# A change to a kernel

A Trainium2 kernel in raw Bass. Each change is traced through the code before it is run; then its result is given, and at the end why.

## The inputs

From the reference program:

~~~python
kernel_name = 'mk_cond_seq_d2_seqx_r4_5f8fd4'
~~~

The reference program's inputs, by name, type and shape:

~~~text
x: float32 [128, 64, 256]
cond_1024: float32 [128, 256]
mask_BxS_bk1: bool [128, 64]
L0_cond_qkv_w: float32 [768, 256]
L0_cond_qkv_b: float32 [768]
L0_cond_proj_w: float32 [256, 256]
L0_cond_proj_b: float32 [256]
L0_cond_fc1_w: float32 [1024, 256]
L0_cond_fc1_b: float32 [1024]
L0_cond_fc2_w: float32 [256, 1024]
L0_cond_fc2_b: float32 [256]
L0_cond_ada_w: float32 [1536, 256]
L0_cond_ada_b: float32 [1536]
L1_cond_W_ada: float32 [256, 256]
L1_cond_b_ada: float32 [256]
L1_cond_ln1_g: float32 [256]
L1_cond_ln1_b: float32 [256]
L1_cond_Wqkv: float32 [3072, 256]
L1_cond_qn_g: float32 [64]
L1_cond_qn_b: float32 [64]
L1_cond_kn_g: float32 [64]
L1_cond_kn_b: float32 [64]
L1_cond_Wout: float32 [256, 1024]
L1_cond_mlp_g: float32 [256]
L1_cond_mlp_b: float32 [256]
L1_cond_Wgate: float32 [8, 256]
L1_cond_fc1s: float32 [8, 1024, 256]
L1_cond_b1s: float32 [8, 1024]
L1_cond_fc2s: float32 [8, 256, 1024]
L1_cond_b2s: float32 [8, 256]
~~~

## The kernel

This version passes the check below. Parts that the changes do not touch are left out, as marked.

~~~python
import numpy as np
import concourse.bass as bass
from concourse import mybir
from contextlib import ExitStack
F32 = mybir.dt.float32
BF16 = mybir.dt.bfloat16
I32 = mybir.dt.int32
U32 = mybir.dt.uint32
U8 = mybir.dt.uint8
F32R = mybir.dt.float32r
ALU = mybir.AluOpType
ACT = mybir.ActivationFunctionType
AX = mybir.AxisListType.X
P = 128
B, S, D = 128, 64, 256
TOK = B * S
NT = TOK // P
DC = D // P
H = 16
# ... lines 20 to 90 left out
    last = n - before - (n - before - first) % by
# ... lines 92 to 98 left out
def later(t):
    return not isinstance(t, int) or t > 0
# ... lines 101 to 103 left out
    return tensor.matmul(to, w_hi, x_hi, start=False, stop=stop)
def split_sum(tensor, to, w_hi, w_lo, x_hi, x_lo, start, stop):
    tensor.matmul(to, w_lo, x_hi, start=start, stop=False, skip_group_check=True)
    tensor.matmul(to, w_hi, x_lo, start=False, stop=False, skip_group_check=True)
    return tensor.matmul(to, w_hi, x_hi, start=False, stop=stop, skip_group_check=True)
class Mem:
    def __init__(self, nc, ctx):
        self.nc, self.ctx, self.sems = nc, ctx, []
    def sb(self, name, shape, dt=F32):
        return self.ctx.enter_context(self.nc.sbuf_tensor(name, shape, dt))
    def ps(self, name, cols):
        return self.ctx.enter_context(self.nc.psum_tensor(name, [P, cols], F32))
    def sem(self, name):
        self.sems.append(self.nc.alloc_semaphore(name))
        return self.sems[-1]
    def clear(self):
        self.nc.all_engine_barrier()
        self.nc.clear_and_free_semaphores(self.sems)
        self.nc.all_engine_barrier()
def attention0_phase(nc, a, g):
    with ExitStack() as ctx:
        m = Mem(nc, ctx)
        VB = 4
        T2 = 2 * P
        HV = HD0 + 1
        xhat = [m.sb(f"a0_xhat{q}", [P, D]) for q in range(2)]
        st = m.sb("a0_st", [P, 6])
        veps = m.sb("a0_veps", [P, 1])
        mv = [m.sb(f"a0_mv{q}", [P, 2]) for q in range(2)]
        rstd = [m.sb(f"a0_rstd{q}", [P, 1]) for q in range(2)]
        hT = m.sb("a0_hT", [P, DC, T2])
        h_hi, h_lo = (m.sb("a0_h_" + n, [P, 2, DC, T2], F32R) for n in ("hi", "lo"))
        qT = m.sb("a0_qT", [P, 2, DC, T2])
        kT = m.sb("a0_kT", [P, 2, DC, T2])
        kbd = m.sb("a0_kbd", [P, DC, 4, P])
        late = m.sb("a0_late", [P, 4 * D * VB])
        pr = m.sb("a0_p", [P, VB, H, S])
        mx = m.sb("a0_mx", [P, H])
        rs = m.sb("a0_rs", [P, H])
        PT = late[:, 0:H * P].rearrange("p (n j q) -> p n j q", n=2, j=H // 2)
        o_sb = m.sb("a0_o", [P, D])
        o_hi, o_lo = (m.sb("a0_o_" + n, [P, DC, P], F32R) for n in ("hi", "lo"))
        wp_hi, wp_lo = (m.sb("a0_wp_" + n, [P, DC, D], F32R) for n in ("hi", "lo"))
        gt = m.sb("a0_gate", [P, D])
        tmps = m.sb("a0_tmp", [P, 2 * D])
        tmp, tmp1 = tmps[:, 0:D], tmps[:, D:2 * D]
        w1, w2 = late[:, H * P:].rearrange("p (c m) -> p c m", c=DC), g.w_stage
        vbB = o_sb[:, :].rearrange("p (c q) -> p c q", c=DC)
        pbB = m.sb("a0_pbB", [P, D])
# ... lines 153 to 159 stand in the diff
        adab = m.sb("a0_adab", [P, 4 * DC])
        bada1, ln1b, shb = (m.sb("a0_" + n, [P, DC]) for n in ("bada1", "ln1b", "shb"))
        parts = [(g.sh_a, 0, 0), (g.sc_a, 1, 0), (g.sh_m, 3, 1), (g.sc_m, 4, 1)]
        jobs = [(tab, k, c, n) for n, (tab, k, _) in enumerate(parts) for c in range(DC)]
        jobs += [(g.sh_1, None, c, 4) for c in range(DC)]
        FIRST = 2 * DC
        b_q, b_k, b_vx = (m.ps("a0_b" + n, 4 * P) for n in ("q", "k", "vx"))
# ... lines 167 to 174 stand in the diff
                 "w_in w_hi w_lo own_hi own_lo vb vb_mm pb").split()
        s = {n: m.sem("a0_" + n) for n in names}
        ident = g.cst[:, C_ID:C_ID + P]
        wqkv_hi, wqkv_lo = g.own_hi, g.own_lo
        FEW = 4
        with nc.Block() as block:
            @block.sync
            def _(sp):
                AHEAD = 14
                def load_x(t):
                    if not isinstance(t, int) or t > 2 * FEW:
                        sp.wait_ge(s["x_in"], 16 * (t - 2 * FEW))
                    sp.dma_start(g.X[:, t, :], a["x"][t]).then_inc(s["x_in"], 16)
                def load_gates(t):
                    if later(t):
                        sp.wait_ge(s["p2"], t)
                    for b in range(2):
                        sp.dma_start(gt[b * S:(b + 1) * S, :],
                                     g.gate_dram[bass.ds(2 * t + b, 1), 0:D].to_broadcast([S, D]))\
                            .then_inc(s["gate"], 16)
                sp.dma_start(cT, a["condT"]).then_inc(s["in_c"], 16)
                sp.dma_start(wada[:, :, 0:2 * D], a["ada_w"][:, :, 0:2 * D]).then_inc(s["in_wada"], 16)
                sp.dma_start(adab[:, :], a["ada_b"]).then_inc(s["in_b"], 16)
                sp.dma_start(g.X[:, 0:FEW, :], a["x"][0:FEW].rearrange("t p d -> p t d")).then_inc(s["in_x0"], 16)
                sp.dma_start(g.wqkv0, a["qkv0_w"]).then_inc(s["in_wqkv"], 16)
                sp.dma_start(g.cst, a["consts"]).then_inc(s["in_consts"], 16)
                sp.dma_start(g.wproj0, a["proj0_w"]).then_inc(s["in_wproj"], 16)
                sp.dma_start(g.qkb0, a["qk0_b"]).then_inc(s["in_qk"], 16)
                sp.dma_start(mask_rows[:, :], a["maskT"]).then_inc(s["in_mask"], 16)
                for b in range(2):
                    sp.dma_start(mask_keys[b * S:(b + 1) * S, :, :],
                                 a["mask"][b:b + 1].to_broadcast([S, NT, S])).then_inc(s["in_mask"], 16)
                sp.dma_start(g.X[:, FEW:2 * FEW, :], a["x"][FEW:2 * FEW].rearrange("t p d -> p t d"))\
                    .then_inc(s["in_x1"], 16)
                sp.dma_start(wada[:, :, 2 * D:], a["ada_w"][:, :, 2 * D:]).then_inc(s["in_wada_rest"], 16)
                sp.dma_start(wada1, a["ada1_w"]).then_inc(s["in_wada_rest"], 16)
                sp.dma_start(bada1[:, :], a["ada1_b"]).then_inc(s["in_b1"], 16)
                sp.dma_start(ln1b[:, :], a["ln1_b"]).then_inc(s["in_b1"], 16)
                for j, k in enumerate((2, 5)):
                    sp.dma_start(gbias[:, j * D:(j + 1) * D],
                                 a["ada_row"][:, k * D:(k + 1) * D].to_broadcast([P, D])).then_inc(s["in_b1"], 16)
                sp.dma_start(g.vb0, a["v0_b"]).then_inc(s["in_vb"], 16)
                sp.dma_start(g.pb0, a["proj0_row"].to_broadcast([P, D])).then_inc(s["in_vb"], 16)
# ... lines 218 to 224 stand in the diff
                sp.dma_start(w1[:, :, :], a["fc1_0_w"]).then_inc(s["w_in"], 16)
                sp.wait_ge(s["own_lo"], 2)
                sp.wait_ge(s["vb_mm"], 1)
                sp.dma_start(w2[:, :, :], a["fc2_0_w"]).then_inc(s["w_in"], 16)
                with sp.Fori(1, NT - AHEAD + 1) as t:
                    load_x(t + AHEAD - 1)
                    load_gates(t)
                with sp.Fori(NT - AHEAD + 1, NT) as t:
                    load_gates(t)
                sp.wait_ge(s["in_ln1g"], 16)
            @block.scalar
            def _(act):
                def step(i, has, turn):
                    def turned_out(n):
                        act.wait_ge(s["pT"], 2 * (i - 4) + n + 1)
                        nc.scalar.copy(PT[:, turn % 2, 4 * n:4 * n + 4, :].rearrange("p j q -> p (j q)"),
                                       b_pt[:, :]).then_inc(s["pT_out"], 1)
                    if has(-4):
                        if has(-6):
                            act.wait_ge(s["o"], i - 5)
                        turned_out(0)
                    if has(-6):
                        act.wait_ge(s["oT"], i - 5)
                        nc.scalar.copy(o_hi[:, :, :], b_pj[:, D:2 * D].rearrange("p (c q) -> p c q", c=DC))\
                            .then_inc(s["o_hi"], 1)
                    if has(-1):
                        act.wait_ge(s["v"], i)
                        if isinstance(i, int) and i == 1:
                            act.wait_ge(s["cleared"], 4)
                        if has(-5):
                            act.wait_ge(s["o"], i - 4)
                        for r in range(2):
                            for b in range(2):
                                last = nc.scalar.copy(
                                    g.vm[r * S:(r + 1) * S, (turn - 1) % VB, b, :, r * HV:r * HV + HD0],
                                    b_vx[b * S:(b + 1) * S, r * P:(r + 1) * P].rearrange("p (j d) -> p j d", d=HD0))
                        last.then_inc(s["vm"], 1)
                    if has(-3):
                        act.wait_ge(s["shifted"], i - 2)
                        pa = pr[:, (turn - 3) % VB, :, :]
                        nc.scalar.activation(pa, pa, ACT.Exp, scale=SCALE0).then_inc(s["exped"], 1)
                    if has(3):
                        act.wait_ge(s["xT"], i + 4)
                        if has(1):
                            act.wait_ge(s["h_lo"], i + 2)
                        for c in range(DC):
                            for b in range(2):
                                col = bass.ds(2 * (i + 3) + b, 1)
                                at = (turn + 3) % 2 * P + b * S
# ... lines 274 to 280 left out
                    if has(-6):
                        act.wait_ge(s["proj"], i - 5)
                        if isinstance(i, int) and i == 6:
# ... lines 284 to 286 left out
                        nc.scalar.copy(tmp[:, :], b_pj[:, 0:D]).then_inc(s["proj_out"], 1)
                    if has(0) and turn % 2 == 0:
# ... lines 289 to 291 left out
                        for c in range(DC):
                            last = nc.scalar.activation(kT[:, turn // 2 % 2, c, :], b_k[:, c * T2:(c + 1) * T2],
                                                        ACT.Identity, bias=g.qkb0[:, DC + c:DC + c + 1])
                        last.then_inc(s["k_out"], 2)
                    if has(0) and turn % 2 == 1:
# ... lines 297 to 299 left out
                        for c in range(DC):
                            last = nc.scalar.activation(qT[:, turn // 2 % 2, c, :], b_q[:, c * T2:(c + 1) * T2],
                                                        ACT.Identity, bias=g.qkb0[:, c:c + 1])
                        last.then_inc(s["q_out"], 2)
                    if isinstance(i, int) and i == -1:
# ... lines 305 to 307 left out
                    if isinstance(i, int) and i == NT + 2:
                        act.wait_ge(s["w_in"], 32)
                        nc.scalar.copy(g.w1_hi, w1[:, :, :]).then_inc(s["w_hi"], 1)
                    if isinstance(i, int) and i == NT + 3:
                        nc.scalar.copy(g.w2_hi, w2[:, :, :]).then_inc(s["w_hi"], 1)
                act.wait_ge(s["in_c"], 16)
                nc.scalar.activation(sT, cT, ACT.Silu).then_inc(s["silu"], 1)
                act.wait_ge(s["in_wqkv"], 16)
                nc.scalar.copy(wqkv_hi, g.wqkv0).then_inc(s["own_hi"], 1)
                act.wait_ge(s["table_out"], FIRST)
# ... lines 318 to 320 left out
            def _(pool):
                def step(i, has, turn):
                    if has(-7):
# ... lines 324 to 326 left out
                        if isinstance(i, int) and i == 7:
                            pool.wait_ge(s["pb"], 1)
                        nc.gpsimd.tensor_tensor(tmp1[:, :], tmp[:, :], pbB[:, :], ALU.add).then_inc(s["p1"], 1)
                        pool.wait_ge(s["p1"], i - 6)
                        pool.wait_ge(s["gate"], 32 * (i - 6))
                        nc.gpsimd.tensor_tensor(tmp1[:, :], tmp1[:, :], gt[:, :], ALU.mult).then_inc(s["p2"], 1)
                        pool.wait_ge(s["p2"], i - 6)
                        nc.gpsimd.tensor_tensor(g.X[:, i - 7, :], g.X[:, i - 7, :], tmp1[:, :], ALU.add)\
                            .then_inc(s["res"], 1)
                    if has(2):
                        at = slice(turn % 2 * P, (turn % 2 + 1) * P)
                        pair = (turn + 2) // 2 % 2
                        pool.wait_ge(s["h_hi"], i + 3)
                        nc.gpsimd.tensor_tensor(h_lo[:, pair, :, at], hT[:, :, at], h_hi[:, pair, :, at].bitcast(F32),
                                                ALU.subtract).then_inc(s["h_lo"], 1)
                    if has(5):
                        pool.wait_ge(s["eps"], i + 6)
                        if has(3):
                            pool.wait_ge(s["xhat"], i + 4)
                        q = (turn + 5) % 2
                        nc.gpsimd.tensor_tensor(rstd[q][:, :], veps[:, :], g.mhalf[:, 0:1], ALU.pow)\
                            .then_inc(s["rstd"], 1)
                    if has(-1):
                        pool.wait_ge(s["k_out"], i)
                        if isinstance(i, int) and i == 1:
                            pool.wait_ge(s["in_consts"], 16)
                            pool.wait_ge(s["hidden"], 8)
                        if has(-2):
                            pool.wait_ge(s["s"], i - 1)
                        toks = slice((turn - 1) % 2 * P, ((turn - 1) % 2 + 1) * P)
                        for c in range(DC):
                            last = nc.gpsimd.tensor_tensor(
                                kbd[:, c, :, :],
                                kT[:, (turn - 1) // 2 % 2, c, toks].unsqueeze(1).to_broadcast([P, 4, P]),
                                g.cst[:, C_QUAD:C_QUAD + 4].unsqueeze(2).to_broadcast([P, 4, P]), ALU.mult)
                        last.then_inc(s["kbd"], 1)
                    if isinstance(i, int) and i == 1:
                        pool.wait_ge(s["own_hi"], 2)
                        nc.gpsimd.tensor_tensor(wp_lo[:, :, :], g.wproj0, wp_hi[:, :, :].bitcast(F32), ALU.subtract)\
                            .then_inc(s["own_lo"], 1)
                nc.gpsimd.memset(g.mhalf[:, :], -0.5).then_inc(s["cleared"], 1)
                nc.gpsimd.memset(g.vm[:, :, :, :, :], 0.0).then_inc(s["cleared"], 1)
                for r in range(2):
                    pool.wait_ge(s["cleared"], r + 2)
                    at = r * HV + HD0
                    nc.gpsimd.memset(g.vm[r * S:(r + 1) * S, :, :, :, at:at + 1], 1.0).then_inc(s["cleared"], 1)
                pool.wait_ge(s["cleared"], 4)
                pipeline_by(VB, pool, step, NT, 5, 7)
            @block.vector
            def _(dve):
                def tables(first, end):
                    for n in range(first, end):
                        tab, k, c, q = jobs[n]
                        dve.wait_ge(s["table_mm"], n + 1)
# ... lines 381 to 390 stand in the diff
                def step(i, has, turn):
                    pa = pr[:, (turn - 2) % VB, :, :]
                    if has(-6):
                        dve.wait_ge(s["o_hi"], i - 5)
                        nc.vector.tensor_tensor(o_lo[:, :, :], b_pj[:, D:2 * D].rearrange("p (c q) -> p c q", c=DC),
                                                o_hi[:, :, :].bitcast(F32), ALU.subtract).then_inc(s["o_lo"], 1)
                    if has(-5):
                        dve.wait_ge(s["o"], i - 4)
                        heads = b_o[:, 0:H * HV].rearrange("p (h d) -> p h d", d=HV)
                        nc.vector.reciprocal(rs[:, :], heads[:, :, HD0]).then_inc(s["recip"], 1)
                        dve.wait_ge(s["recip"], i - 4)
                        if has(-6):
                            dve.wait_ge(s["oT"], i - 5)
                        nc.vector.tensor_tensor(o_sb[:, :].rearrange("p (h d) -> p h d", h=H), heads[:, :, 0:HD0],
                                                rs[:, :].unsqueeze(2).to_broadcast([P, H, HD0]), ALU.mult)\
                            .then_inc(s["normed"], 1)
                    if has(2):
                        at = slice(turn % 2 * P, (turn % 2 + 1) * P)
                        dve.wait_ge(s["hT"], i + 3)
                        if turn % 2 == 0 and has(-1):
                            dve.wait_ge(s["v"], i)
                        nc.vector.reduce_max(h_hi[:, (turn + 2) // 2 % 2, :, at], hT[:, :, at].unsqueeze(3), AX)\
                            .then_inc(s["h_hi"], 1)
                    if has(4):
                        dve.wait_ge(s["rstd"], i + 5)
                        if has(2):
                            dve.wait_ge(s["xT"], i + 3)
                        q = turn % 2
                        nc.vector.tensor_scalar(xhat[q][:, :], g.X[:, i + 4, :], mv[q][:, 0:1], rstd[q][:, 0:1],
                                                ALU.subtract, ALU.mult).then_inc(s["xhat"], 1)
                    if has(5):
                        if isinstance(i, int) and i + 5 < 2 * FEW:
                            dve.wait_ge(s["in_x0" if i + 5 < FEW else "in_x1"], 16)
                        else:
                            dve.wait_ge(s["x_in"], 16 * (i + 6 - 2 * FEW))
                        nc.vector.bn_stats(st[:, :], g.X[:, i + 5, :]).then_inc(s["stats"], 1)
                        if has(3):
                            dve.wait_ge(s["xhat"], i + 4)
                        dve.wait_ge(s["stats"], i + 6)
                        dve.sem_inc(s["dve_held"], 1)
                        nc.vector.bn_aggr(mv[(turn + 5) % 2][:, :], st[:, :]).then_inc(s["aggr"], 1)
                        dve.wait_ge(s["aggr"], i + 6)
                        if has(4):
# ... lines 434 to 439 stand in the diff
                        nc.vector.scalar_tensor_tensor(
                            scores, scores, g.mrow[:, bass.ds(i - 2, 1)],
                            g.hidden[:, i - 2, :].unsqueeze(1).to_broadcast([P, H, S]),
                            ALU.mult, ALU.add).then_inc(s["scored"], 1)
                        dve.wait_ge(s["scored"], i - 1)
                        nc.vector.reduce_max(mx[:, :], scores, AX).then_inc(s["maxed"], 1)
                        dve.wait_ge(s["maxed"], i - 1)
                        if has(-6):
                            dve.wait_ge(s["pT"], 2 * (i - 5))
                        nc.vector.tensor_tensor(pa, scores, mx[:, :].unsqueeze(2).to_broadcast([P, H, S]),
                                                ALU.subtract).then_inc(s["shifted"], 1)
                    if isinstance(i, int) and i == -4:
                        tables(0, FIRST)
                    if isinstance(i, int) and i == -3:
                        dve.wait_ge(s["own_hi"], 1)
                        nc.vector.tensor_tensor(wqkv_lo, g.wqkv0, wqkv_hi.bitcast(F32), ALU.subtract)\
                            .then_inc(s["own_lo"], 1)
                    if isinstance(i, int) and i == -2:
                        dve.wait_ge(s["in_mask"], 48)
                        nc.vector.tensor_scalar(g.mrow, mask_rows[:, :], 1.0, None, ALU.mult).then_inc(s["hide"], 1)
                        nc.vector.tensor_scalar(hide[:, :], mask_rows[:, :], -HIDE, None, ALU.mult)\
                            .then_inc(s["hide"], 1)
                        dve.wait_ge(s["hide"], 2)
                    if isinstance(i, int) and -1 <= i < 1:
                        for n in range(4 * (i + 1), 4 * (i + 2)):
                            part = slice(n * (NT // 8), (n + 1) * (NT // 8))
                            nc.vector.scalar_tensor_tensor(
# ... lines 467 to 487 stand in the diff
                        dve.wait_ge(s["w_hi"], 1)
                        nc.vector.tensor_tensor(g.w1_lo, w1[:, :, :], g.w1_hi.bitcast(F32), ALU.subtract)\
                            .then_inc(s["w_lo"], 1)
                pipeline_by(VB, dve, step, NT, 5, 6)
                dve.wait_ge(s["w_hi"], 2)
                nc.vector.tensor_tensor(g.w2_lo, w2[:, :, :], g.w2_hi.bitcast(F32), ALU.subtract)\
                    .then_inc(s["w_lo"], 1)
                dve.wait_ge(s["w_lo"], 2)
            @block.tensor
            def _(pe):
# ... lines 498 to 509 stand in the diff
                    pair = turn // 2 % 2
                    def turn_probs(n):
                        for k in range(4):
                            j = 4 * n + k
                            last = nc.tensor.transpose(
                                b_pt[:, k * P:(k + 1) * P],
                                pr[:, turn % VB, 2 * j:2 * j + 2, :].rearrange("p h k -> p (h k)"), ident)
                        last.then_inc(s["pT"], 1)
                    def product(to, off, done):
                        for n in range(DC):
                            cols = slice((off + n) * P, (off + n + 1) * P)
                            for kc in range(DC):
                                last = split_sum(nc.tensor, to[:, n * T2:(n + 1) * T2], wqkv_hi[:, kc, cols],
                                                 wqkv_lo[:, kc, cols], h_hi[:, pair, kc, :], h_lo[:, pair, kc, :],
                                                 n == 0 and kc == 0, kc == DC - 1)
                        last.then_inc(s[done], 2)
                    if has(-4):
                        pe.wait_ge(s["exped"], i - 3)
                        if has(-5):
                            pe.wait_ge(s["pT_out"], 2 * (i - 4))
                        turn_probs(0)
                    if has(-6):
                        pe.wait_ge(s["normed"], i - 5)
                        if has(-7):
                            pe.wait_ge(s["proj_out"], i - 6)
                        elif isinstance(i, int) and i == 6:
                            pe.wait_ge(s["pb"], 1)
                            pe.wait_ge(s["own_lo"], 2)
                        for c in range(DC):
                            last = nc.tensor.transpose(b_pj[:, D + c * P:D + (c + 1) * P],
                                                       o_sb[:, c * P:(c + 1) * P], ident)
                        last.then_inc(s["oT"], 1)
                    if has(-5):
# ... lines 543 to 548 stand in the diff
                                last = nc.tensor.matmul(b_o[toks, 2 * j * HV:2 * (j + 1) * HV],
                                                        PT[:, (turn - 5) % 2, j, toks],
                                                        g.vm[:, (turn - 5) % VB, b, j, :], start=True, stop=True)
                        last.then_inc(s["o"], 1)
                    if has(-4):
                        pe.wait_ge(s["pT_out"], 2 * (i - 4) + 1)
                        turn_probs(1)
                    if has(0) and turn % 2 == 0:
                        pe.wait_ge(s["h_lo"], i + 2)
                        if isinstance(i, int) and i == 0:
                            pe.wait_ge(s["own_lo"], 1)
                            pe.wait_ge(s["table_out"], FIRST)
                        if has(-2):
                            pe.wait_ge(s["k_out"], i)
                        product(b_k, DC, "k")
                    if has(0) and turn % 2 == 1:
                        if has(-2):
                            pe.wait_ge(s["q_out"], i - 1)
                        product(b_q, 0, "q")
                    if has(3):
                        pe.wait_ge(s["xhat"], i + 4)
                        if has(-1):
                            pe.wait_ge(s["vm"], i)
                        elif later(i + 3):
                            pe.wait_ge(s["hT"], i + 3)
                        for c in range(DC):
                            last = nc.tensor.transpose(b_vx[:, D + c * P:D + (c + 1) * P],
                                                       xhat[(turn + 3) % 2][:, c * P:(c + 1) * P], ident)
                        last.then_inc(s["xT"], 1)
# ... lines 578 to 585 stand in the diff
                        for c in range(DC):
                            for r in range(2):
                                feats = slice(r * S, (r + 1) * S)
                                for b in range(2):
                                    at = turn % 2 * P + b * S
                                    toks = slice(b * S, (b + 1) * S)
                                    last = nc.tensor.matmul(b_s[toks, r * 512 + c * 256:r * 512 + (c + 1) * 256],
                                                            qT[feats, (turn - 2) // 2 % 2, c, at:at + S],
                                                            kbd[feats, c, :, toks], start=True, stop=True)
                        last.then_inc(s["s"], 1)
                    if has(-6):
                        pe.wait_ge(s["o_lo"], i - 5)
                        for kc in range(DC):
                            last = split_product(nc.tensor, b_pj[:, 0:D], o_hi[:, kc, :], o_lo[:, kc, :],
                                                 wp_hi[:, kc, :], wp_lo[:, kc, :], kc == 0, kc == DC - 1)
                        last.then_inc(s["proj"], 1)
                    if has(0):
                        if has(3):
                            pe.wait_ge(s["hT"], i + 4)
                        elif has(-1):
                            pe.wait_ge(s["vm"], i)
                        toks = slice(turn % 2 * P, (turn % 2 + 1) * P)
                        for kc in range(DC):
                            last = split_product(nc.tensor, b_vx[:, 0:D], h_hi[:, pair, kc, toks], h_lo[:, pair, kc, toks],
# ... lines 610 to 626 stand in the diff
                        last.then_inc(s["vb_mm"], 1)
                pe.wait_ge(s["silu"], 1)
                pe.wait_ge(s["in_wada"], 16)
                tables(0, FIRST)
                pe.wait_ge(s["in_consts"], 16)
                pipeline_by(VB, pe, step, NT, 3, 6)
        m.clear()
def mlp0_phase(nc, a, g):
    with ExitStack() as ctx:
        m = Mem(nc, ctx)
        b1 = m.sb("m0_b1", [P, MC])
        b2 = m.sb("m0_b2", [P, D])
        xhat = m.sb("m0_xhat", [P, GT, D])
        st = m.sb("m0_st", [P, GT, 6])
        mv = m.sb("m0_mv", [P, GT, 2])
        veps = m.sb("m0_veps", [P, GT])
        rstd = m.sb("m0_rstd", [P, GT])
        hT = m.sb("m0_hT", [P, DC, GTOK])
        h_hi, h_lo = (m.sb("m0_h_" + n, [P, 2, DC, GTOK], F32R) for n in ("hi", "lo"))
        RING = 4
        LAG = 2
        uf = m.sb("m0_u", [P, RING, GTOK])
        u_hi, u_lo = (m.sb("m0_u_" + n, [P, RING, GTOK], F32R) for n in ("hi", "lo"))
        gt = m.sb("m0_gate", [P, GT, D])
        tmp = m.sb("m0_tmp", [P, 2, D])
        tmp2 = m.sb("m0_tmp2", [P, 2, D])
        wst = m.sb("wst", [P, DC, WQK])
        wsum = m.sb("wsum", [P, DC, WQK // HD1])
        wmean = m.sb("wmean", [P, DC, WQK // HD1])
        b_u = [m.ps(f"m0_bu{j}", GTOK) for j in range(2)]
        b_x = [m.ps(f"m0_bx{j}", GTOK) for j in range(DC)]
        b_y = [[m.ps(f"m0_by{p}{q}", 2 * D) for q in range(2)] for p in range(2)]
        names = ("b1 b2 gate stats aggr eps rstd xhat xT hT h_hi h_lo u gelu u_hi u_lo y p1 p2 res held "
                 "wst wsum wmean wcen wsplit").split()
        s = {n: m.sem("m0_" + n) for n in names}
        ident = g.cst[:, C_ID:C_ID + P]
        with nc.Block() as block:
            @block.sync
            def _(sp):
                sp.dma_start(b1[:, :], a["fc1_0_b"]).then_inc(s["b1"], 16)
                sp.dma_start(b2[:, :], a["fc2_0_row"].to_broadcast([P, D])).then_inc(s["b2"], 16)
                def load_gates(i):
                    if later(i):
                        sp.wait_ge(s["p2"], 2 * i)
                    for b in range(2):
                        rows = g.gate_dram[bass.ds(2 * GT * i, 2 * GT), D:2 * D]\
                            .rearrange("(t b) d -> b t d", b=2)
                        sp.dma_start(gt[b * S:(b + 1) * S, :, :], rows[b:b + 1].to_broadcast([S, GT, D]))\
                            .then_inc(s["gate"], 16)
# ... lines 676 to 732 left out
            def _(dve):
                def moments(i):
# ... lines 735 to 743 left out
                    nc.vector.tensor_scalar(veps[:, :], mv[:, :, 1], EPS0, None, ALU.add).then_inc(s["eps"], 1)
# ... lines 745 to 776 left out
                def add(i, p, q):
# ... lines 778 to 784 left out
                    nc.vector.tensor_tensor(tmp[:, :, :], b_y[p][q][:, :].rearrange("p (k d) -> p k d", k=2),
                                            b2[:, :].unsqueeze(1).to_broadcast([P, 2, D]), ALU.add)\
# ... lines 787 to 791 left out
                    nc.vector.tensor_tensor(g.X[:, tiles, :], g.X[:, tiles, :], tmp2[:, :, :], ALU.add)\
# ... lines 793 to 798 left out
                def step(i, has, turn):
                    for n in range(MC):
# ... lines 801 to 804 left out
                        if has(-1) and n in (2, 3):
                            add(i - 1, (turn - 1) % 2, n - 2)
# ... lines 807 to 863 left out
def attention1_phase(nc, a, out, g):
    with ExitStack() as ctx:
# ... lines 866 to 878 left out
        qT, kT = m.sb("a1_qT", [P, H // 2, P]), m.sb("a1_kT", [P, H // 2, P])
# ... lines 880 to 902 left out
        with nc.Block() as block:
# ... lines 904 to 915 left out
            def _(act):
                def step(i, has, turn):
# ... lines 918 to 964 left out
                    if has(0):
                        act.wait_ge(s["qkT"], i + 1)
                        nc.scalar.activation(qT[:, :, :].rearrange("p j t -> p (j t)"), b_qk[:, 0:V1], ACT.Identity,
# ... lines 968 to 993 left out
            def _(dve):
                def step(i, has):
# ... lines 996 to 1009 left out
                    def moments(n):
                        dve.wait_ge(s["red"], QG * i + n + 1)
                        nc.vector.tensor_scalar(vq[:, 8 * n:8 * n + 8], ss[:, 8 * n:8 * n + 8], 1.0 / HD1, EPS1,
                                                ALU.mult, ALU.add).then_inc(s["vq"], 1)
                    if has(0):
                        dve.wait_ge(s["xT"], i + 1)
                        for c in range(DC):
                            last = nc.vector.scalar_tensor_tensor(
# ... lines 1018 to 1021 left out
                                ALU.mult, ALU.add)
# ... lines 1023 to 1045 left out
                    if has(-2):
# ... lines 1047 to 1050 left out
                        nc.vector.tensor_tensor(xs[:, :], g.X[:, i - 2, :], b_b[0][:, 0:D], ALU.add)\
                            .then_inc(s["res"], 1)
                    if has(1):
                        dve.wait_ge(s["aggr"], i + 2)
                        nc.vector.tensor_scalar(veps[:, :], mv[:, 1:2], EPS1, None, ALU.add).then_inc(s["eps"], 1)
# ... lines 1056 to 1100 left out
            def _(pe):
                def step(i, has, turn):
                    def scores():
# ... lines 1104 to 1109 left out
                        for j in range(H // 2):
                            for r in range(2):
                                feats = slice(r * HD1, (r + 1) * HD1)
                                for b in range(2):
                                    toks = slice(b * S, (b + 1) * S)
                                    last = nc.tensor.matmul(b_a[toks, r * BK + j * S:r * BK + (j + 1) * S],
                                                            qT[feats, j, toks], kT[feats, j, toks],
# ... lines 1117 to 1125 left out
                    def turn_qk(first, end):
                        for n in range(first, end):
# ... lines 1128 to 1130 left out
                        if end == QG:
# ... lines 1132 to 1224 left out
def route_phase(nc, a, g):
    with ExitStack() as ctx:
# ... lines 1227 to 1263 left out
        names = ("max sub exp sum recip prob prob_t saved tr part key low_part count count_a counted digit base cand "
                 "masks scan pre off place turned slots ints lo hi hot_hi hot_lo tables pair pair_p lists tiles rows_out held "
# ... lines 1266 to 1278 left out
        with whole, nc.Block() as block:
# ... lines 1280 to 1290 left out
            def _(act):
                def table_part(kind, q):
# ... lines 1293 to 1298 left out
                    nc.scalar.activation(to, src.to_broadcast([P, NT // 2 // PARTS, R, 2]), ACT.Copy,
                                         scale=float(R) if kind == 1 else 1.0).then_inc(s["tables"], 1)
# ... lines 1301 to 1346 left out
            def _(dve):
# ... lines 1348 to 1364 left out
                for i in range(2 * STAGE):
# ... lines 1366 to 1371 left out
                    for c in range(2):
                        nc.vector.tensor_scalar(junk[:, c, :], x[:, :], now[:, c:c + 1], None,
                                                ALU.is_ge, ALU.add, accum_out=cnt[:, c:c + 1])\
# ... lines 1375 to 1377 left out
                    else:
                        nc.vector.scalar_tensor_tensor(base[:, :], cst[:, C_SIGN:C_SIGN + RADIX], now[:, 4:5],
                                                       row_of(i + 1), ALU.mult, ALU.add).then_inc(s["base"], 1)
# ... lines 1381 to 1393 left out
                    nc.vector.scalar_tensor_tensor(cand[:, :], step_of(i), dig[:, 0:1], base[:, :],
                                                   ALU.mult, ALU.add).then_inc(s["cand"], 1)
                    if i == STAGE - 1:
                        dve.wait_ge(s["cand"], STAGE)
                        dve.wait_ge(s["low_part"], 1)
                        nc.vector.scalar_tensor_tensor(key[:, :], hif[:, :], cand[:, 4:5], lof[:, :],
                                                       ALU.subtract, ALU.add).then_inc(s["key"], 1)
# ... lines 1401 to 1405 left out
                nc.vector.tensor_tensor_scan(inc_g[:, :], ones[:, :], gt[:, :], 0.0, ALU.mult, ALU.add)\
# ... lines 1407 to 1409 left out
                nc.vector.tensor_tensor_scan(inc_e[:, :], ones[:, :], eq[:, :], 0.0, ALU.mult, ALU.add)\
# ... lines 1411 to 1415 left out
                nc.vector.scalar_tensor_tensor(sg[:, :], inc_g[:, :], off[:, 0:1], gt[:, :], ALU.add, ALU.mult)\
# ... lines 1417 to 1421 left out
                nc.vector.scalar_tensor_tensor(se[:, :], inc_e[:, :], off[:, 1:2], eq[:, :], ALU.add, ALU.mult)\
                    .then_inc(s["place"], 1)
                dve.wait_ge(s["place"], 2)
                nc.vector.tensor_tensor(place[:, :], sg[:, :], se[:, :], ALU.add).then_inc(s["place"], 1)
                seen = b_t[:, :].rearrange("p (b e m) -> p b e m", b=4, e=E)
                dve.wait_ge(s["turned"], 1)
                nc.vector.tensor_scalar(slot[:, :, :].rearrange("p e (m b) -> p b e m", b=4), seen, -1.0, None, ALU.add)\
# ... lines 1429 to 1439 left out
                dve.wait_ge(s["tables"], 3 * PARTS)
# ... lines 1441 to 1443 left out
                for e in range(E + 2):
# ... lines 1445 to 1457 left out
                    if 1 <= e <= E:
                        j = e - 1
                        dve.wait_ge(s["tiles"], e)
                        for q in range(4):
                            cols = slice(SH * q, SH * (q + 1))
                            nc.vector.tensor_tensor(g.rows[R * q:R * (q + 1), j, :], tiles[:, cols],
                                                    b_l[j % 2][0:R, R + SH * q:R + SH * (q + 1)], ALU.add)\
# ... lines 1465 to 1504 left out
def experts_phase(nc, a, out, g):
    with ExitStack() as ctx:
# ... lines 1507 to 1536 left out
        with nc.Block() as block:
# ... lines 1538 to 1587 left out
            def _(pool):
                rows_of = g.tok_dram.rearrange("t p d -> (t p) d")
                out_rows = out.rearrange("t p d -> (t p) d")
                for i in range(-1, NI + 1):
# ... lines 1592 to 1615 left out
                    if 1 <= i:
# ... lines 1617 to 1621 left out
                        for k in range(GT):
# ... lines 1623 to 1626 left out
                            nc.gpsimd.indirect_dma_start(
                                out_rows, bass.IndirectOffsetOnAxis(g.rows[:, e, c:c + 1], 0),
                                ys[h][:, k, :], None, compute_op=ALU.add).then_inc(s[f"added{h}"], 16)
# ... lines 1630 to 1632 left out
            def _(dve):
# ... lines 1634 to 1643 left out
                def moments(i):
# ... lines 1645 to 1661 left out
                    nc.vector.tensor_scalar(veps[:, :], mv[:, :, 1], EPS1, None, ALU.add).then_inc(s["eps"], 1)
# ... lines 1663 to 1677 left out
                def weigh(i, q):
# ... lines 1679 to 1686 left out
                    nc.vector.tensor_tensor(tmp[:, :, :], b_y[i % 2][q][:, :].rearrange("p (k d) -> p k d", k=2),
                                            b2[:, e:e + 1, :].to_broadcast([P, 2, D]), ALU.add).then_inc(s["y1"], 1)
# ... lines 1689 to 1777 left out
def program(nc, a, out, phases=9):
    with ExitStack() as ctx:
# ... lines 1780 to 1783 left out
        g.sh_1 = m.sb("shift_1", [P, DC, B])
# ... lines 1785 to 1790 left out
        g.gate_dram = nc.dram_tensor("gates_of_rows", [B, 2 * D], F32, kind="Internal").ap()
        with ExitStack() as ctx0:
# ... lines 1793 to 1799 left out
            g.sh_m, g.sc_m = (m0.sb(n, [P, DC, B]) for n in ("shift_mlp", "scale_mlp"))
            with ExitStack() as ctx1:
                m1 = Mem(nc, ctx1)
                g.sh_a, g.sc_a = (m1.sb(n, [P, DC, B]) for n in ("shift_msa", "scale_msa"))
# ... lines 1804 to 1883 left out
def kernel(**inputs):
# ... lines 1885 to 1893 left out
    return r.results[0]["out"].reshape(B, S, D)
~~~

## The check

Each version is built for the chip and then run in the instruction-level simulator with its race detector on. The run must end, and the outputs must be finite and agree with the reference within bounds. A version can fail by a data race, a semaphore race, a deadlock, NaN or inf, wrong values, a read of memory that it has not written, or a refusal by the build. The simulator fills memory that was never written with NaN and refuses most reads of bytes that still belong to an earlier tile.

## Change 1, to the kernel above

~~~diff
--- before.py
+++ after.py
@@ -153,7 +153,7 @@
         wada = late[:, 0:DC * 6 * D].rearrange("p (c m) -> p c m", c=DC)
         wada1 = late[:, DC * 6 * D:DC * 7 * D].rearrange("p (c m) -> p c m", c=DC)
         gbias, gates = late[:, DC * 7 * D:DC * 8 * D], tmps
-        cT, sT = (qT[:, n, :, 0:B] for n in range(2))
+        cT, sT = qT[:, 0, :, 0:B], o_sb[:, :].rearrange("p (c b) -> p c b", c=DC)
         mask_keys = kbd[:, :, :, :].rearrange("p c j q -> p (c j q)").bitcast(U8).rearrange("p (t k) -> p t k", t=NT)
         mask_rows = m.sb("a0_mask_rows", [P, NT], U8)
         hide = m.sb("a0_hide", [P, NT])
@@ -167,8 +167,8 @@
         b_s = m.ps("a0_bs", H * S)
         b_pt = m.ps("a0_bpt", 4 * P)
         b_o, b_pj = m.ps("a0_bo", 4 * P), m.ps("a0_bpj", 2 * D)
-        banks = [b_pt, b_o, b_q, b_k]
-        table_bank = [banks[n] if n < FIRST else banks[n % 2] for n in range(len(jobs))]
+        table_at = [bank[:, 0:P] for bank in (b_pt, b_o, b_q, b_k)]
+        table_at += [b_pt[:, n * P:(n + 1) * P] for n in range(4)] + [b_pj[:, n * P:(n + 1) * P] for n in range(2)]
         names = ("in_c in_wada in_wada_rest in_b in_b1 in_x0 in_x1 in_wqkv in_wproj in_vb in_qk in_consts in_mask in_ln1g "
                  "silu table_mm table_out gate_mm gate_out gate_saved cleared hide hidden shb x_in stats aggr eps rstd xhat xT hT h_hi h_lo q k v q_out k_out kbd vm s scored maxed "
                  "shifted exped recip pT pT_out o normed oT o_hi o_lo proj proj_out p1 p2 res gate pe_held dve_held "
@@ -218,7 +218,7 @@
                 sp.dma_start(g.ln1g, a["ln1_g"]).then_inc(s["in_ln1g"], 16)
                 for t in range(2 * FEW, AHEAD):
                     load_x(t)
-                sp.wait_ge(s["gate_out"], 2)
+                sp.wait_ge(s["gate_out"], 1)
                 sp.dma_start(g.gate_dram, gates[:, :]).then_inc(s["gate_saved"], 16)
                 sp.wait_ge(s["gate_saved"], 16)
                 load_gates(0)
@@ -381,10 +381,10 @@
                         if n == 0:
                             dve.wait_ge(s["in_b"], 16)
                         if k is None:
-                            last = nc.vector.tensor_scalar(tab[:, c, :], table_bank[n][:, 0:P], shb[:, c:c + 1], None,
+                            last = nc.vector.tensor_scalar(tab[:, c, :], table_at[n], shb[:, c:c + 1], None,
                                                            ALU.add)
                         else:
-                            last = nc.vector.tensor_scalar(tab[:, c, :], table_bank[n][:, 0:P],
+                            last = nc.vector.tensor_scalar(tab[:, c, :], table_at[n],
                                                            adab[:, 2 * q + c:2 * q + c + 1], float(q % 2),
                                                            ALU.add, ALU.add)
                         last.then_inc(s["table_out"], 1)
@@ -434,6 +434,15 @@
                             dve.wait_ge(s["rstd"], i + 5)
                         nc.vector.tensor_scalar(veps[:, :], mv[(turn + 5) % 2][:, 1:2], EPS0, None, ALU.add)\
                             .then_inc(s["eps"], 1)
+                    if isinstance(i, int) and i == 2:
+                        dve.wait_ge(s["in_b1"], 64)
+                        nc.vector.tensor_tensor(shb[:, :], bada1[:, :], ln1b[:, :], ALU.add).then_inc(s["shb"], 1)
+                        tables(FIRST, 2 * FIRST)
+                    if isinstance(i, int) and i == 3:
+                        dve.wait_ge(s["shb"], 1)
+                        tables(2 * FIRST, len(jobs))
+                        dve.wait_ge(s["gate_mm"], 1)
+                        nc.vector.tensor_tensor(gates[:, :], b_o[:, :], gbias, ALU.add).then_inc(s["gate_out"], 1)
                     if has(-2):
                         dve.wait_ge(s["s"], i - 1)
                         scores = b_s[:, :].rearrange("p (h k) -> p h k", h=H)
@@ -467,21 +476,12 @@
                                 g.hidden[:, part, :], mask_keys[:, part, :], -1.0,
                                 hide[:, part].unsqueeze(2).to_broadcast([P, NT // 8, S]), ALU.add, ALU.mult)\
                                 .then_inc(s["hidden"], 1)
-                    if isinstance(i, int) and i == 0:
-                        dve.wait_ge(s["in_b1"], 64)
-                        nc.vector.tensor_tensor(shb[:, :], bada1[:, :], ln1b[:, :], ALU.add).then_inc(s["shb"], 1)
-                        dve.wait_ge(s["shb"], 1)
-                        tables(FIRST, len(jobs))
-                        for j in range(2):
-                            dve.wait_ge(s["gate_mm"], j + 1)
-                            nc.vector.tensor_tensor(gates[:, j * D:(j + 1) * D], b_s[:, 512 * j:512 * j + D],
-                                                    gbias[:, j * D:(j + 1) * D], ALU.add).then_inc(s["gate_out"], 1)
                     if isinstance(i, int) and i == 3:
                         dve.wait_ge(s["in_vb"], 32)
                         for c in range(DC):
                             last = nc.vector.tensor_copy(vbB[:, c, :], g.vb0[:, c:c + 1].to_broadcast([P, P]))
                         last.then_inc(s["vb"], 1)
-                    if isinstance(i, int) and i == 4:
+                    if isinstance(i, int) and i == 5:
                         dve.wait_ge(s["vb_mm"], 1)
                         nc.vector.tensor_tensor(pbB[:, :], b_pj[:, 0:D], g.pb0, ALU.add).then_inc(s["pb"], 1)
                     if isinstance(i, int) and i == NT + 3:
@@ -498,12 +498,12 @@
                 def tables(first, end):
                     for n in range(first, end):
                         tab, k, c, _ = jobs[n]
-                        if n >= FIRST:
-                            pe.wait_ge(s["table_out"], max(FIRST, n - 1))
+                        if n == FIRST:
+                            pe.wait_ge(s["table_out"], FIRST)
                         for kc in range(DC):
                             w = wada1[:, kc, c * P:(c + 1) * P] if k is None else \
                                 wada[:, kc, k * D + c * P:k * D + (c + 1) * P]
-                            last = nc.tensor.matmul(table_bank[n][:, 0:P], w, sT[:, kc, :],
+                            last = nc.tensor.matmul(table_at[n], w, sT[:, kc, :],
                                                     start=(kc == 0), stop=(kc == DC - 1))
                         last.then_inc(s["table_mm"], 1)
                 def step(i, has, turn):
@@ -543,6 +543,8 @@
                         if has(-6):
                             pe.wait_ge(s["normed"], i - 5)
                         pe.wait_ge(s["pT_out"], 2 * (i - 4))
+                        if isinstance(i, int) and i == 5:
+                            pe.wait_ge(s["gate_out"], 1)
                         for j in range(H // 2):
                             for b in range(2):
                                 toks = slice(b * S, (b + 1) * S)
@@ -578,8 +580,6 @@
                     if has(-2):
                         pe.wait_ge(s["kbd"], i - 1)
                         pe.wait_ge(s["q_out"], i - 1)
-                        if isinstance(i, int) and i == 2:
-                            pe.wait_ge(s["gate_out"], 2)
                         if has(-3):
                             pe.wait_ge(s["shifted"], i - 2)
                         pe.sem_inc(s["pe_held"], 1)
@@ -610,17 +610,20 @@
                                                  wqkv_hi[:, kc, 2 * D:3 * D], wqkv_lo[:, kc, 2 * D:3 * D],
                                                  kc == 0, kc == DC - 1)
                         last.then_inc(s["v"], 1)
-                    if isinstance(i, int) and i == 0:
+                    if isinstance(i, int) and i == 1:
                         pe.wait_ge(s["in_wada_rest"], 32)
-                        tables(FIRST, len(jobs))
+                        tables(FIRST, 2 * FIRST)
+                    if isinstance(i, int) and i == 2:
+                        tables(2 * FIRST, len(jobs))
                         for j, k in enumerate((2, 5)):
                             for kc in range(DC):
-                                last = nc.tensor.matmul(b_s[:, 512 * j:512 * j + D], sT[:, kc, :],
+                                last = nc.tensor.matmul(b_o[:, j * D:(j + 1) * D], sT[:, kc, :],
                                                         wada[:, kc, k * D:(k + 1) * D],
                                                         start=(kc == 0), stop=(kc == DC - 1))
-                            last.then_inc(s["gate_mm"], 1)
-                    if isinstance(i, int) and i == 3:
+                        last.then_inc(s["gate_mm"], 1)
+                    if isinstance(i, int) and i == 4:
                         pe.wait_ge(s["vb"], 1)
+                        pe.wait_ge(s["table_out"], len(jobs))
                         for kc in range(DC):
                             last = nc.tensor.matmul(b_pj[:, 0:D], vbB[:, kc, :], g.wproj0[:, kc, :],
                                                     start=(kc == 0), stop=(kc == DC - 1))
~~~

### Trace

1. Hunks in order.
 - h1: `sT` moves from `qT[:, 1, :, 0:B]` to a view of `o_sb` ([P, 2, 128]); `cT` stays in `qT`.
 - h2: `table_bank` becomes `table_at`: jobs 0-3 in `b_pt`, `b_o`, `b_q`, `b_k`; jobs 4-7 in four column blocks of `b_pt`; jobs 8-9 in two blocks of `b_pj`.
 - h3: sync waits `gate_out` 1 instead of 2.
 - h4: DVE `tables` reads `table_at[n]`.
 - h5, h6: DVE moves `shb` and jobs 4-7 to step 2, jobs 8-9 and the gate add to step 3; `pbB` moves from step 4 to 5.
 - h7: PE `tables` waits on `table_out` only at n == 4.
 - h8, h9: the `gate_out` wait moves from PE step 2 (scores) to PE step 5 (`b_o`).
 - h10: PE issues jobs 4-7 in step 1, jobs 8-9 and gates in step 2 (gates into `b_o`, one increment); `vb_mm` moves to step 4 with a `table_out` 10 wait.

2. Shapes. DC = 2, so FIRST = 4 and `len(jobs)` = 8 + 2 = 10. `table_at` has 4 + 4 + 2 = 10 entries of 128 fp32 columns. `o_sb` has 256 columns, giving 2 x 128 for `sT`. The gates fill `b_o[:, 0:512]`, one bank, matching `gates` and `gbias` at 512 columns each. All fit.

3. Is `sT` overwritten too soon? `vbB` is also `o_sb`. DVE writes `vbB` in step 3 after `dve.wait_ge(s["gate_mm"], 1)`, and that increment sits on the last gate matmul, PE's last read of `sT`. `normed` first writes `o_sb` in DVE step 5 after `o` >= 1, which PE raises in step 5, behind the `vb_mm` matmuls of step 4. The Trainium skill's TensorE page says matmuls complete in program order, so `vbB` has been read by then. Silu writes `sT` before PE's `silu` wait.

4. Does `qT` still hold anything needed? `cT` is read by Silu on ACT; the step 1 `qT` write waits for a product that follows the `silu` wait in PE. The move closes there.

5. Wada and `gbias` lifetime. `PT` is `late[:, 0:2048]` and overlays `wada`; ACT writes it first in step 4 after `pT` >= 1, from PE step 4, past the gate matmuls of step 2. `w1` (`late[:, 2048:]`, covering `wada1` and `gbias`) is loaded after `sp.wait_ge(s["gate_saved"], 16)`, which follows `gate_out`, hence the `gbias` read and every earlier table matmul.

6. Reuse of the banks afterwards.
 - `b_pt`: `turn_probs` in step 4 waits `exped` 1, which needs `shifted` 1, produced by DVE step 2 after `tables(4, 8)`.
 - `b_o`: PE step 5 waits `gate_out` 1.
 - `b_pj`: `vb_mm` waits `table_out` 10; the step 6 transposes wait `pb` 1.
 - Removing the `gate_out` wait before scores is consistent, since `b_s` no longer carries gates.

7. Deadlock? DVE step 2 needs jobs 4-7 from PE step 1, whose `xhat` 5 comes from DVE step 0. PE step 2 needs `xhat` 6 (DVE step 1), `kbd` 1 (after `hidden` 8, DVE steps -1 and 0) and `hT` 6 (ACT after `xT` 6). DVE step 3 needs `rstd` 8, whose `eps` 8 is raised in DVE step 2 before its tables. DVE step 5 waits `vb_mm` from PE step 4; PE step 5 needs `gate_out` from DVE step 3. No cycle appears in the printed lines; ACT lines 284-286 and 297-299 are left out.

8. `gate_out` counts: one DVE increment, waits of 1 on sync and PE. `gate_mm`: one increment, wait of 1. `shb` is written in step 2 and read in step 3 after its wait. Counts agree.

9. What orders DVE reads against PE writes inside the shared bank `b_pt`? PE step 1 issues jobs 4, 5, 6, 7 back to back; each ends in `last.then_inc(s["table_mm"], 1)`, and the only wait is `if n == FIRST: pe.wait_ge(s["table_out"], FIRST)`. DVE waits `table_mm` >= n + 1. So at n = 4 the value 5 releases a read of `b_pt[:, 0:128]`, while job 5 may be writing `b_pt[:, 128:256]`. Columns are disjoint, but all 512 fp32 columns make one 2 KiB bank over the same partitions.

10. Could DVE step 2 be held until job 7 is done? Its earlier waits on PE progress are `hT` 5, `xT` 5 and, as the turn is even, `v` 2. The `v` 2 increment is on PE step 1's product, issued just before `tables(FIRST, 2 * FIRST)`. The remaining waits (`rstd`, `in_x1`, `xhat`, `stats`, `aggr`, `in_b1`) concern DVE, Pool and DMA. None reaches `table_mm` 8, so the lag of one step is not an ordering.

11. Jobs 8 and 9 in `b_pj`. PE step 2 issues `xT` 6, then scores, the value product, job 8 and job 9. DVE step 3 needs only `hT` 6 and `xT` 6 from that step besides DVE step 2's `s` 1, so it can already sit at `table_mm` >= 9. It then reads `b_pj[:, 0:128]` as PE starts job 9 into `b_pj[:, 128:256]`. Here the overlap is likely in time, not merely permitted.

12. Is same-bank access at different columns a fault? The Trainium skill's PSUM page says a TensorE write and a VectorE read in one bank and quadrant at once raise a collision even on disjoint columns, and asks for semaphores by bank. The old code fit that: alternating `b_pt`/`b_o` with `pe.wait_ge(s["table_out"], max(FIRST, n - 1))` meant a bank's reader finished before its next writer. `b_vx` likewise separates its halves with `vm` and `hT` waits. The removed wait was the ordering, and nothing replaces it.

13. The gates avoid this: both halves of `b_o` are written before the single `gate_mm` increment. The `start` flag of each later job clears bits in its bank, but earlier groups there are already complete, so values stay intact apart from the collision.

14. Weighing: lifetimes, counts and progress hold. The fault is DVE reads of `b_pt` and `b_pj` unordered with PE's next job in the same bank, first in job 4 against job 5, and most exposed in job 8 against job 9. The forecast is a PSUM bank conflict reported as a data race; the residual doubt is whether the detector judges disjoint columns by bank.

Verdict before the run: it fails with a data race (chance of passing: 30 in 100).

### Result

The version failed with a data race.

~~~text
PsumBankConflict: PSUM bank conflict (core 0): DVE READ(a0_bpt) and the earlier PE WRITE(a0_bpt) both use PSUM bank 5, partitions 0-31, and nothing orders them: the earlier instruction is PE instruction #62 and engine DVE is only synchronized with PE instructions through #56.
Prior Instruction I-2036 :  PE Matmult out=[dt.float32@a0_bpt_set+384:[[512, 128], [1, 128]]] in=[dt.float32@a0_o_set+128:[[256, 128], [1, 128]], dt.float32@a0_late_set+2688:[[4096, 128], [1, 128]]] start_tensor_calc=False stop_tensor_calc=True tile_size=(128, 128) tile_position=(0, 0)  update:S[a0_table_mm]++1
Current Instruction I-1346 : DVE TensorScalarPtr wait:S[a0_table_mm]>=5 out=[dt.float32@shift_mlp_set:[[256, 128], [1, 128]]] in=[dt.float32@a0_bpt_set:[[512, 128], [1, 128]], dt.float32@a0_adab_set+4:[[8, 128], [1, 1]], 0] op0=AluOpType.add reverse0=False op1=AluOpType.add reverse1=False apply_transpose=False is_tensor_scalar_addr=False is_scalar_tensor_tensor=False is_tensor_tensor_scan=False negate_second_output=False  update:S[a0_table_out]++1
~~~

## Trying a fix

Step 9 found it. DVE's job 4 read of `a0_bpt` is released by `table_mm` 5, covering PE through #56; #62 is job 7 at column 384 of bank 5. `b_pj` repeats the slip, as step 11 says. DVE must wait for each batch's last job.

~~~diff
--- before.py
+++ after.py
@@ -378,5 +378,5 @@
                     for n in range(first, end):
                         tab, k, c, q = jobs[n]
-                        dve.wait_ge(s["table_mm"], n + 1)
+                        dve.wait_ge(s["table_mm"], end)
                         if n == 0:
                             dve.wait_ge(s["in_b"], 16)
~~~

DVE now waits for `table_mm` 4, 8 and 10, so each shared bank has all its jobs before its first read, in `b_pt` and `b_pj` alike. PE waits for no read within a batch, and needs nothing from DVE's later steps to finish jobs 7 and 9, so no cycle arises. Later writes to the banks stay behind `exped`, `gate_out` and `table_out`. The left-out ACT lines, which may hold a stale wait, are the remaining risk. Chance of passing: 88 in 100.

The patched version passed the check.

The run confirms that waiting for `end` cures the fault; the `b_pj` half was not tested alone, and nothing was run on a chip. It adds a little order too: jobs 0 to 3 sit in four banks, and `n + 1` sufficed there. The forecast's "all its jobs before its first read" is false for `b_pt`: job 0 is read before jobs 4 to 7. The stale ACT wait was a guess at left-out lines.

## Why change 1 failed

The deciding rule is the Trainium skill's PSUM page: order between two engines goes by bank and 32-partition quadrant, not by columns. Before the change, alternating `b_pt` and `b_o` with PE's wait for `max(FIRST, n - 1)` on `table_out` kept it. On a chip (not run), an overlap raises `PSUM_COLLISION` and can return wrong data, by that page.

The trace in hindsight. The forecast was right, by the real cause. Step 9 decided it; steps 10 and 12 rule out another ordering and supply the bank rule.

Step 14 names "first in job 4 against job 5", a pair that is indeed unordered; the reported pair is job 4's read against job 7's write, so the exposure reaches past the next job to every later job of that batch in the bank.

Step 11's second fault, job 8 against job 9 in `b_pj`, was not reported before the stop; the patched version waits 10 there, so it lacks it. Its "likely in time" is not shown by a run.

The result settles step 14's doubt: the checker judges by bank. Step 7 noted left-out ACT lines; the pass supports its no-deadlock finding.

To carry over. When a change puts several matmul results into columns of one PSUM bank, check that each read there by another engine is ordered against every matmul that writes the same bank and quadrant, either because the reader waits for that matmul or because TensorE waits for the read before it issues the matmul. Disjoint columns do not keep two engines apart.
